# A change to a kernel

A Trainium2 kernel in raw Bass. Each change is traced through the code before it is run; then its result is given, and at the end why.

## The inputs

From the reference program:

~~~python
kernel_name = 'mk_decoder_preln_d2_seqx_r4_78df49'
~~~

The reference program's inputs, by name, type and shape:

~~~text
x: float32 [8, 256, 512]
ctx_2048: float32 [8, 256, 512]
mask_BxS2_ik0: int32 [8, 256]
L0_attn_w_qkv: float32 [1536, 512]
L0_attn_w_out: float32 [512, 512]
L0_attn_w_c1: float32 [128, 512]
L0_attn_w_c2: float32 [1, 128]
L0_xattn_Wq: float32 [512, 512]
L0_xattn_bq: float32 [512]
L0_xattn_Wk: float32 [512, 512]
L0_xattn_bk: float32 [512]
L0_xattn_Wv: float32 [512, 512]
L0_xattn_bv: float32 [512]
L0_xattn_Wo: float32 [512, 512]
L0_xattn_bo: float32 [512]
L0_xattn_ln_gamma: float32 [512]
L0_xattn_ln_beta: float32 [512]
L0_xattn_residual_scale: float32 []
L0_ffn_gate_weight: float32 [64, 512]
L0_ffn_Wg: float32 [64, 352, 512]
L0_ffn_Wu: float32 [64, 352, 512]
L0_ffn_Wd: float32 [64, 512, 352]
L0_ffn_Sg: float32 [704, 512]
L0_ffn_Su: float32 [704, 512]
L0_ffn_Sd: float32 [512, 704]
L1_attn_in_proj_w: float32 [1284, 512]
L1_attn_conv_w: float32 [768, 4]
L1_attn_conv_b: float32 [768]
L1_attn_dt_bias: float32 [4]
L1_attn_A_log: float32 [4]
L1_attn_D: float32 [4]
L1_attn_norm_w: float32 [512]
L1_attn_out_proj_w: float32 [512, 512]
L1_xattn_gamma: float32 []
L1_ffn_Wr: float32 [512, 8]
L1_ffn_br: float32 [8]
L1_ffn_W1: float32 [512, 2048]
L1_ffn_b1: float32 [2048]
L1_ffn_W2: float32 [2048, 512]
L1_ffn_b2: float32 [512]
L1_ffn_A1: float32 [8, 16, 512]
L1_ffn_B1: float32 [8, 2048, 16]
L1_ffn_A2: float32 [8, 16, 2048]
L1_ffn_B2: float32 [8, 512, 16]
~~~

## The kernel

This version passes the check below. Parts that the changes do not touch are left out, as marked.

~~~python
from contextlib import ExitStack
import numpy as np
import concourse.bass as bass
from concourse import mybir
ALU = mybir.AluOpType
ACT = mybir.ActivationFunctionType
AX = mybir.AxisListType
F32 = mybir.dt.float32
U32 = mybir.dt.uint32
I32 = mybir.dt.int32
F32R = mybir.dt.float32r
BF16 = mybir.dt.bfloat16
P = 128
NSEQ, S, D = 8, 256, 512
T = NSEQ * S
NT = S // P
KC = D // P
# ... lines 18 to 29 left out
E, M, TOPK = 64, 352, 6
# ... lines 31 to 38 left out
PRODUCTS = ((0, 0), (0, 1), (1, 0))
DROPPED = 1 << 15
TURN_SEMS = """
stats_ready rstd_ready normed_ready rowsT_psum colsT_ready dve_link pool_link attn_ready out_psum
resid_ready
""".split()
TURN_SEMS_1 = """
beta_added qk_proj qk_raw_ready rope_cos_ready rope_ready v_psum v_ready scores_psum lmin_ready
# ... lines 47 to 53 stand in the diff
act_sh_ready ahi_ready alo_ready down_psum shared_ready left_ready place_ready route_ready sel_ready pos_psum slot_ready route_init
hr_in0 hr_in1 xr_in0 xr_in1 so_out0 so_out1 rt_out0 rt_out1
""".split()
TURN_SEMS_3 = """
h_hi_ready h_lo_ready cx_hi_ready cx_lo_ready srec_ready recT_psum rec_ready
xbc_psum xbc_raw_ready conv_ready convtanh_ready xbc_ready z_psum ztanh_ready zs_ready dt_psum
# ... lines 60 to 66 stand in the diff
        self.nc, self.ctx, self.by_name, self.counts = nc, ctx, {}, {}
        shared = max(TURN_SEMS_1, TURN_SEMS_2, TURN_SEMS_3, key=len)
# ... lines 69 to 99 left out
def layernorm_stats(dve, sy, src, st, mv, before=None):
# ... lines 101 to 105 left out
def layernorm_apply(dve, sy, k, src, dst, mv, rstd):
    for j in range(NT):
        dve.wait_ge(sy["rstd_ready"], NT * k + j + 1)
        dve.tensor_scalar(dst[:, j, :], src[:, j, :], mv[:, j, 0:1], rstd[:, j:j + 1],
                          ALU.subtract, ALU.mult).then_inc(sy["normed_ready"], 1)
def layernorm_rows(dve, sy, k, src, dst, st, mv, rstd, before=None):
# ... lines 112 to 120 left out
    for kc in range(KC):
        ins = pe.transpose(bank[:, kc * P:(kc + 1) * P], src[:, j, kc * P:(kc + 1) * P], ident)
    return ins
def project_pe(pe, out, lhs_of, rhs_of, chunks=KC):
    for kc in range(chunks):
        ins = pe.matmul(out, lhs_of(kc), rhs_of(kc), start=(kc == 0), stop=(kc == chunks - 1))
    return ins
PER_SEQ = {"qk_proj": 2 * KC, "qk_raw_ready": 2 * KC, "rope_cos_ready": KC,
           "rope_ready": KC, "v_psum": NT, "v_ready": NT, "scores_psum": LPAIRS, "lmin_ready": LPAIRS,
           "probs_ready": 2 * LPAIRS, "probsT_psum": LPAIRS, "probsT_ready": LPAIRS, "pv_psum": KC, "lrec_ready": KC,
           "lrecT_psum": KC, "lrec_copied": KC, "attn_ready": KC, "out_psum": NT, "resid_ready": NT, "xk_psum": KC,
           "xk_ready": KC, "xv_psum": NT, "xv_ready": NT, "xq_psum": KC, "xq_ready": KC, "xs_psum": LPAIRS,
           "clipped_ready": 2 * LPAIRS, "xprobs_ready": LPAIRS, "xpv_psum": KC, "xrec_ready": 1, "xrecT_psum": 2,
           "xrec_copied": 2, "xattn_ready": 2, "delta_psum": NT, "delta_taken": NT, "clip_bounds": 1, "beta_added": 1}
def due(name, i, k):
    return i * PER_SEQ[name] + k
def shared_weights(nc, ctx, kept):
    def right(name, shape):
# ... lines 139 to 144 stand in the diff
    tiles["gamma"] = right("gamma", [P, D])
    tiles["norm"] = {n: right(n, shape) for n, shape in (("st", [P, NT, 6]), ("mv", [P, NT, 2]), ("ve", [P, NT]), ("rstd", [P, NT]))}
    right("slab", [P, 4 * PARTS + 6 * SEQ + NT * D])
    base, hi_lo = nc.sbuf_top, tuple(enumerate(("hi", "lo")))
    def view(name, at, shape, dt=F32):
        return nc.alloc_sbuf_tensor_at(name, [P] + shape, dt, offset=base + 4 * at)
    tiles["w_slot"] = [view(f"w_slot{b}", b * SLOT, [KC, 2, D], F32R) for b in range(2)]
    for i, n in enumerate(("w_out", "w_xk", "w_xv")):
        tiles[n] = view(n, 2 * SLOT + i * KC * D, [KC, D])
    rest = 2 * SLOT + 3 * KC * D
    tiles["ctxT"], tiles["hn"], tiles["xv"] = (view("ctxT", rest, [KC, S]), view("hn", rest + SEQ, [NT, D]),
                                               view("xv", rest + 2 * SEQ, [NT, D]))
    tiles["xn"], tiles["hr1"] = (view(n, 4 * PARTS + 6 * SEQ, [NT, D]) for n in ("xn", "hr1"))
    cols = 4 * PARTS
    tiles["gu2"] = [[view(f"{n}_{part}", (2 * i + j) * PARTS, [KC, MS], F32R) for j, part in hi_lo]
                    for i, n in enumerate(("sg", "su"))]
    tiles["h32"] = [view(f"hrT{b}", cols + b * SEQ, [KC, S]) for b in range(2)]
    tiles["hT2"] = {r: [view(f"hrT{r}_{part}", cols + (2 + 2 * i + j) * SEQ, [KC, S], F32R) for j, part in hi_lo]
                    for i, r in enumerate((0, 2))}
    WGU, XT, GATES = 2 * KC * M, KC * CAP, NM * CAP
    tiles["wd2"] = [[view(f"wd_{part}0", cols + j * DOWN, [NM, D], F32R) for j, part in hi_lo],
                    [view(f"wd_{part}1", 2 * WGU + j * DOWN, [NM, D], F32R) for j, part in hi_lo]]
    tiles["xT2"] = [[view(f"xT_{part}0", cols + 2 * DOWN + j * XT, [KC, CAP], F32R) for j, part in hi_lo],
# ... lines 168 to 173 left out
def first_experts(nc, kept, held):
    def right(name, shape, dt=F32):
        return kept.enter_context(nc.sbuf_tensor(name, shape, dt, side="right"))
# ... lines 177 to 199 left out
    for t, (c0, w) in enumerate(C_TILES):
# ... lines 201 to 206 left out
    for kc in range(KC):
# ... lines 208 to 233 left out
def phase1(nc, sy, const, dr, held, nseq=NSEQ):
    with ExitStack() as ctx:
        def sb(name, shape, dt=F32):
            return ctx.enter_context(nc.sbuf_tensor(name, shape, dt))
        w_slot, w_out = held["w_slot"], held["w_out"]
        w_x = {"k": held["w_xk"], "v": held["w_xv"], "o": sb("w_xo", [P, KC, D])}
# ... lines 240 to 245 left out
        hi = sb("hi", [P, NT])
# ... lines 247 to 249 left out
        hT2 = [sb(f"hT_{part}", [P, KC, S], F32R) for part in ("hi", "lo")]
        oT = sb("oT", [P, KC, S])
# ... lines 252 to 258 stand in the diff
        v, v_mid, xv = sb("v", [P, NT, D]), sb("v_mid", [P, D]), held["xv"]
        probs = sb("probs", [P, 3, 2, S])
# ... lines 261 to 266 left out
        xrec = recb[:, 0, :]
        st, mv, ve, rstd = (held["norm"][n] for n in ("st", "mv", "ve", "rstd"))
# ... lines 269 to 274 stand in the diff
            if u < XQ:
# ... lines 276 to 281 stand in the diff
            return 16 * (u // 2 + 1)
        def loaded(u, i):
# ... lines 284 to 290 left out
        def norm_delta(i):
            return 4 * i + (3 if i < last else 2)
# ... lines 293 to 298 left out
        def normed_out(i):
            return NT * (3 * i + (3 if i < last else 2))
# ... lines 301 to 304 left out
        def key_bank(i, c):
            return bank(7 if i >= 1 and c < 2 else 2 + c % 2)
# ... lines 307 to 313 stand in the diff
        @block.sync
        def _(sp):
# ... lines 316 to 320 left out
            def store(i):
                sp.wait_ge(sy["normed_ready"], normed_out(i) + NT)
                sp.dma_start(dr["normed_rows"][i].rearrange("(t p) d -> p t d", p=P), h[:]).then_inc(sy["rows_out"], 16)
                sp.dma_start(dr["mid"][i], x[:]).then_inc(sy["rows_out"], 16)
            def shift_values(i):
                sp.wait_ge(sy["v_ready"], due("v_ready", i, NT))
                sp.dma_start(v_mid[0:HALF, :], v[HALF:P, 0, :]).then_inc(sy["vs_in"], 16)
                sp.dma_start(v_mid[HALF:P, :], v[0:HALF, 1, :]).then_inc(sy["vs_in"], 16)
            def load_raw(u, n, end, sem):
                first = raw_piece(u, n)
                sp.dma_start(first if end == n + 1 else flat[("w_sg", "w_su", "w_sd")[u]][:, n * D:end * D],
                             dr["w_units"][:, u, n * D:end * D]).then_inc(sy[sem], 16)
            def store_unit(u):
                sp.wait_ge(sy["w_lo"], split_done(u, KC - 1))
# ... lines 335 to 349 left out
            for dst, src in ((rs, "rs"), (bk, "bk"), (bq, "bq"), (w_x["k"], "w_xk"), (w_x["v"], "w_xv"),
                             (w_out, "w_out"), (w_x["o"], "w_xo")):
                sp.dma_start(dst[:], dr[src]).then_inc(sy["w1b_in"], 16)
            for dst, rows in ((rows_bc[:, 0:2, :], slice(0, 2)), (gamma[:].unsqueeze(1), slice(2, 3)),
                              (rows_bc[:, 2:3, :], slice(3, 4))):
                sp.dma_start(dst, dr["rows_bc"][:, rows, :]).then_inc(sy["w1b_in"], 16)
            sp.dma_start(held["w_gate"][:], dr["w_gate"]).then_inc(sy["shared_in"], 16)
            for i in range(nseq):
                if i == 0:
# ... lines 359 to 361 left out
                    store_unit(XQ)
                else:
# ... lines 364 to 369 left out
                    load_unit(XQ)
                if i < last:
                    sp.wait_ge(sy["v_psum"], due("v_psum", i, NT))
                    if i == 0:
                        sp.wait_ge(sy["slot_a"], stored(V))
# ... lines 375 to 379 left out
                    load_ctx(i + 1)
                    sp.wait_ge(sy["xq_psum"], due("xq_psum", i, KC))
# ... lines 382 to 404 stand in the diff
            rstd_pool(pool, sy, norm_in(0), mv, ve, rstd, const["minus_half"])
            sy.link(pool, "pool_link", pool.memset(one_hot[:], 0.0))
# ... lines 407 to 416 left out
            for i in range(nseq):
# ... lines 418 to 434 left out
                if i == 0:
                    pool.wait_ge(sy["w1b_in"], n_late * 16)
# ... lines 437 to 444 left out
            for j in range(NT):
                cols = slice(j * P, (j + 1) * P)
                pool.wait_ge(sy["hrT0_hi"], j + 1)
                pool.tensor_tensor(cols2[1][:, :, cols], h32[0][:, :, cols], cols2[0][:, :, cols].bitcast(F32), ALU.subtract
                                   ).then_inc(sy["colsT_lo"], 1)
            sy.end_turn(pool, 0, 0, "pool_link")
        @block.scalar
        def _(act):
            def split_hi(u, n):
# ... lines 454 to 456 left out
                if u == XQ:
                    act.wait_ge(sy["w1b_in"], n_late * 16)
                else:
                    act.wait_ge(sy["wq_in" if u == Q else "w1_in"], 16 if u == Q else n_early * 16)
                act.activation(w_slot[u % 2][:, n, 0, :], raw_piece(u, n), ACT.Copy).then_inc(sy["w_hi"], 1)
# ... lines 462 to 467 left out
            def keys_copy(i, first, end):
                for c in range(first, end):
# ... lines 470 to 475 left out
            def copy_recips(i, c):
                act.wait_ge(sy["lrecT_psum"], due("lrecT_psum", i, c + 1))
                if c >= 2:
# ... lines 479 to 486 stand in the diff
            def shared_chunks_hi(first, end):
                for n in range(first, end):
                    for gu in range(2):
                        shared_hi(gu, n)
            def shared_rows(j):
                cols = slice(j * P, (j + 1) * P)
                act.wait_ge(sy["rowsT_psum"], turned_all + j + 1)
                act.activation(h32[0][:, :, cols], hr_bank[:, :].rearrange("p (c t) -> p c t", c=KC), ACT.Copy
                               ).then_inc(sy["colsT_ready"], 1)
                act.wait_ge(sy["colsT_ready"], turned_all + j + 1)
                act.activation(cols2[0][:, :, cols], h32[0][:, :, cols], ACT.Copy).then_inc(sy["hrT0_hi"], 1)
# ... lines 498 to 507 left out
            for i in range(nseq):
# ... lines 509 to 515 left out
                for n in range(LPAIRS):
# ... lines 517 to 528 left out
                        values_copy(i, 1)
                    if i == 0 and 2 <= n < 2 + KC:
                        split_hi(XQ, n - 2)
# ... lines 532 to 538 stand in the diff
                cols_copy(turned_attn(i))
                for c in range(KC):
                    act.wait_ge(sy["xq_psum"], due("xq_psum", i, c + 1))
                    act.activation(qk[:, c, :], bank(6 + c % 2)[:, 0:S], ACT.Identity, bias=bq[:, c:c + 1]
                                   ).then_inc(sy["xq_ready"], 1)
                for n in range(LPAIRS):
# ... lines 545 to 547 left out
                    if i < last and n in (0, LPAIRS - 1):
                        keys_copy(i + 1, n // (LPAIRS - 1), n // (LPAIRS - 1) + 1)
                    if i == last:
                        shared_opening(n)
                if i < last:
                    cols_copy(turned_in(i + 1))
                else:
                    shared_chunks_hi(2, 4)
                for half in range(2):
# ... lines 557 to 566 stand in the diff
            def rows_to_cols(src, normed, at):
                for j in range(NT):
                    pe.wait_ge(sy["normed_ready"], normed + j + 1)
                    transposes_pe(pe, ident, src, turned_bank(at, j), j).then_inc(sy["rowsT_psum"], 1)
            def products(out, lhs_of, rhs_of, order, first=0, end=3):
                for m in range(first, end):
                    lp, rp = order[m]
                    for kc in range(KC):
# ... lines 575 to 580 stand in the diff
            def weights_in(u, i, n):
                if i == 0:
                    pe.wait_ge(sy["w_lo"], split_done(u, n))
                elif n == KC - 1 or u != V:
                    pe.wait_ge(sy[f"slot_{'ab'[u % 2]}"], loaded(u, i))
            def keys(i, chunks):
                for c in chunks:
# ... lines 588 to 591 left out
                    if i >= 1 and c >= 2:
                        pe.wait_ge(sy["colsT_lo"], turned_in(i) + NT)
                    project_pe(pe, key_bank(i, c)[:, 0:S], lambda kc: w_x["k"][:, kc, c * P:(c + 1) * P],
# ... lines 595 to 604 left out
            def values(i, j):
# ... lines 606 to 608 left out
                products(bank(6 + j)[:, :], lambda p, kc: hT2[p][:, kc, j * P:(j + 1) * P],
                         lambda p, kc: w_slot[0][:, kc, p, :], PRODUCTS).then_inc(sy["v_psum"], 1)
# ... lines 611 to 637 left out
            def local_values(i, c):
                pe.wait_ge(sy["probsT_ready"], due("probsT_ready", i, 2 * c + 2))
                if c >= 2:
                    pe.wait_ge(sy["attn_ready"], due("attn_ready", i, c - 1))
                if c == 0:
                    pe.wait_ge(sy["vs_in"], 2 * 16 * (i + 1))
# ... lines 644 to 657 left out
            def cross_values(j):
                project_pe(pe, bank(2 + j)[:, :], lambda kc: ctxT[:, kc, j * P:(j + 1) * P],
                           lambda kc: w_x["v"][:, kc, :]).then_inc(sy["xv_psum"], 1)
            def cross_scores(i, n):
                if n >= 2:
                    pe.wait_ge(sy["clipped_ready"], due("clipped_ready", i, 2 * (n - 1)))
                for kt in range(NT):
                    for k in range(2):
                        rows = slice((2 * (n % 2) + k) * HD, (2 * (n % 2) + k + 1) * HD)
# ... lines 667 to 670 left out
            def cross_heads(i, c):
# ... lines 672 to 679 left out
                for kt in range(NT):
                    for r in range(HPC):
                        hh = c * HPC + r
                        ins = pe.matmul(bank(6)[r * HD:(r + 1) * HD, 0:S], one_hot[:, c, :],
                                        xprobs[:, (hh // 2) % 4, kt, hh % 2, :], start=(c == 0 and kt == 0),
                                        stop=(c == KC - 1 and kt == NT - 1), tile_position=(0, r * HD),
# ... lines 686 to 692 stand in the diff
            def shared_gate_up(n, gu):
                m, w = MS_CHUNKS[n]
                pe.wait_ge(sy["colsT_lo"], turned_all + NT)
                pe.wait_ge(sy["w_lo"], split_all + 2 * n + gu + 1)
                products(bank(2 + n)[0:w, gu * S:(gu + 1) * S], lambda p, kc: gu2[gu][p][:, kc, m:m + w],
                         lambda p, kc: cols2[p][:, kc, :], PRODUCTS)
            rows_to_cols(hn, normed_in(0), turned_in(0))
            for i in range(nseq):
                pe.wait_ge(sy["colsT_lo"], turned_in(i) + NT)
# ... lines 702 to 716 left out
                if i == 0:
                    pe.wait_ge(sy["w1b_in"], n_late * 16)
                    pe.wait_ge(sy["ctx_in"], 16)
                    pe.wait_ge(sy["init1"], 1)
# ... lines 721 to 730 stand in the diff
                weights_in(XQ, i, KC - 1)
                for c in range(2):
                    from_columns(bank(6 + c)[:, 0:S], XQ, c, 0, 2)
                pe.wait_ge(sy["colsT_lo"], turned_attn(i) + NT)
                for c in range(2):
                    from_columns(bank(6 + c)[:, 0:S], XQ, c, 2, 3).then_inc(sy["xq_psum"], 1)
                for c in range(2, KC):
                    pe.wait_ge(sy["xq_ready"], due("xq_ready", i, c - 1))
                    from_columns(bank(6 + c % 2)[:, 0:S], XQ, c).then_inc(sy["xq_psum"], 1)
                pe.wait_ge(sy["xq_ready"], due("xq_ready", i, KC))
                pe.wait_ge(sy["xv_ready"], due("xv_ready", i, NT))
                for n in range(LPAIRS + 2):
                    if n < LPAIRS:
                        cross_scores(i, n)
                    if i < last and n == 1:
                        pe.wait_ge(sy["ctx_in"], (i + 2) * 16)
                        keys(i + 1, (0,))
                    if i < last and n == LPAIRS + 1:
                        keys(i + 1, (1,))
                    if i == last and n in (1, 5):
# ... lines 751 to 754 left out
                if i < last:
# ... lines 756 to 763 left out
                        ins.then_inc(sy["xrecT_psum"], 1)
                if i < last:
# ... lines 766 to 775 stand in the diff
            def ln(ins):
                sy.link(dve, "dve_link", ins)
# ... lines 778 to 789 left out
            def take_delta(i, j):
                dve.wait_ge(sy["delta_psum"], due("delta_psum", i, j + 1))
# ... lines 792 to 797 left out
            def centred(i, j):
                dve.wait_ge(sy["stats_ready"], NT * norm_delta(i) + j + 1)
                ln(dve.scalar_tensor_tensor(out=h[:, j, :], in0=h[:, j, :], scalar=mv[:, j, 0:1],
                                            in1=gamma[:], op0=ALU.subtract, op1=ALU.mult))
# ... lines 802 to 814 left out
                                ).then_inc(sy["lrec_ready"], 1)
            def divide(i, c):
# ... lines 817 to 822 stand in the diff
                                  ).then_inc(sy["resid_ready"], 1)
                dve.wait_ge(sy["resid_ready"], due("resid_ready", i, j + 1))
            def split_lo(u, n):
                dve.wait_ge(sy["w_hi"], split_done(u, n))
                dve.tensor_tensor(w_slot[u % 2][:, n, 1, :], raw_piece(u, n), w_slot[u % 2][:, n, 0, :].bitcast(F32),
                                  ALU.subtract).then_inc(sy["w_lo"], 1)
            def shared_lo(at):
                (m, w), gu = MS_CHUNKS[at // 2], at % 2
                dve.wait_ge(sy["w_hi"], split_all + at + 1)
                dve.tensor_tensor(gu2[gu][1][:, :, m:m + w], held[("w_sg", "w_su")[gu]][:, :, m:m + w],
                                  gu2[gu][0][:, :, m:m + w].bitcast(F32), ALU.subtract).then_inc(sy["w_lo"], 1)
            def cols_lo(at):
                for j in range(NT):
                    cols = slice(j * P, (j + 1) * P)
                    dve.wait_ge(sy["colsT_ready"], at + j + 1)
                    dve.tensor_tensor(hT2[1][:, :, cols], turned_bank(at, j)[:, :].rearrange("p (c t) -> p c t", c=KC),
                                      hT2[0][:, :, cols].bitcast(F32), ALU.subtract).then_inc(sy["colsT_lo"], 1)
# ... lines 840 to 847 left out
            for i in range(nseq):
# ... lines 849 to 861 left out
                for n in range(LPAIRS + 2):
# ... lines 863 to 878 left out
                    if i == 0 and 3 <= n < 3 + KC:
                        split_lo(XQ, n - 3)
# ... lines 881 to 887 stand in the diff
                else:
                    dve.wait_ge(sy["rows_out"], i * 32)
# ... lines 890 to 898 left out
                if i < last:
# ... lines 900 to 902 left out
                for n in range(LPAIRS):
# ... lines 904 to 906 left out
                    for kt in range(NT):
                        dve.tensor_scalar(xprobs[:, n % 4, kt], bank_pair(2 * (n % 2))[:, :, kt * S:(kt + 1) * S],
                                          hi[:, kt:kt + 1], -SCORE_CLIP * ROOT_HD, ALU.min, ALU.max
                                          ).then_inc(sy["clipped_ready"], 1)
                    if i == last and n in SHARED_LO:
# ... lines 912 to 914 left out
                if i < last:
                    cols_lo(turned_in(i + 1))
                for half in range(2):
                    dve.wait_ge(sy["xrec_copied"], due("xrec_copied", i, half + 1))
# ... lines 919 to 924 stand in the diff
            for at in range(9, 2 * len(MS_CHUNKS)):
                shared_lo(at)
            take_delta(last, 1)
            sy.end_turn(dve, 0, 0, "dve_link")
def shared_expert(nc, sy, const, dr, held, first, nseq=NSEQ):
    with ExitStack() as ctx:
        def sb(name, shape, dt=F32):
            return ctx.enter_context(nc.sbuf_tensor(name, shape, dt))
        def parts(name, shape):
            return [sb(f"{name}_{part}", shape, F32R) for part in ("hi", "lo")]
        NM = len(MS_CHUNKS)
        CHUNKS = NM * nseq
        w_gate, raw = held["w_gate"], (held["w_sg"], held["w_su"])
# ... lines 938 to 970 left out
        ident, bank = const["ident"], const["bank"]
# ... lines 972 to 977 left out
        def in_cycle(g, phase, first=0):
# ... lines 979 to 993 left out
        def _(sp):
# ... lines 995 to 1042 left out
        def _(pool):
            def rows_lo(s, j):
                pool.wait_ge(sy["hThi_ready"], NT * s + j + 1)
                cols = slice(j * P, (j + 1) * P)
                pool.tensor_tensor(hT2[s % 3][1][:, :, cols], h32[s % 2][:, :, cols],
                                   hT2[s % 3][0][:, :, cols].bitcast(F32), ALU.subtract).then_inc(sy["hTlo_ready"], 1)
# ... lines 1049 to 1097 left out
        def _(act):
# ... lines 1099 to 1152 left out
        def _(pe):
# ... lines 1154 to 1235 left out
        def _(dve):
# ... lines 1237 to 1266 left out
            def act_lo(g):
                w = MS_CHUNKS[g % NM][1]
                dve.wait_ge(sy["ahi_ready"], g + 1)
                dve.tensor_tensor(a2[1][0:w, g % 3, :], a[0:w, g % 2, :], a2[0][0:w, g % 3, :].bitcast(F32),
                                  ALU.subtract).then_inc(sy["alo_ready"], 1)
# ... lines 1272 to 1350 left out
            for g in range(CHUNKS + 1):
# ... lines 1352 to 1379 left out
                if g in GATE_UP_AT:
                    gu = GATE_UP_AT.index(g)
                    dve.wait_ge(sy["wgu_hi"], gu + 1)
                    dve.tensor_tensor(first["wgu2"][1][:, gu], first["wgu"][0][:, gu],
                                      first["wgu2"][0][:, gu].bitcast(F32), ALU.subtract).then_inc(sy["wgu_lo"], 1)
# ... lines 1385 to 1392 left out
def phase2(nc, sy, const, dr, next_weights, held, first):
    with ExitStack() as ctx:
        def sb(name, shape, dt=F32):
            return ctx.enter_context(nc.sbuf_tensor(name, shape, dt))
        def parts(name, shape, b):
            return [sb(f"{name}_{part}{b}", shape, F32R) for part in ("hi", "lo")]
# ... lines 1399 to 1404 left out
        ident, bank = const["ident"], const["bank"]
# ... lines 1406 to 1417 left out
        def _(sp):
# ... lines 1419 to 1433 left out
        def _(pool):
# ... lines 1435 to 1448 left out
        def _(act):
# ... lines 1450 to 1463 left out
            def step(e, n, b, first, q):
# ... lines 1465 to 1489 left out
                for half in range(2):
                    act.dma_start(expert_out[bass.ds(e * CAP + P, SMALL), half * (D // 2):(half + 1) * (D // 2)],
                                  yo[b][half * SMALL:(half + 1) * SMALL, 1, 0:D // 2]).then_inc(sy[f"eout{b}"], 16)
# ... lines 1493 to 1496 left out
        def _(pe):
# ... lines 1498 to 1529 left out
        def _(dve):
# ... lines 1531 to 1550 left out
            def step(e, n, b, first, q):
# ... lines 1552 to 1558 left out
                for m, (m0, w) in enumerate(M_CHUNKS):
                    whole = P if first else w
                    g, hi, lo = bank(2 + m), aT2[b][0][0:whole, m, :], aT2[b][1][0:whole, m, :]
# ... lines 1562 to 1572 left out
                    dve.tensor_copy(hi, act[0:whole, m, :]).then_inc(sy["ehi_ready"], 1)
# ... lines 1574 to 1596 left out
FC = F // P
# ... lines 1598 to 1604 left out
def mixer_weights(nc, ctx, dr, rows):
    shapes = {"w_in": [P, KC, D + XBC + MH], "small": [P, 64], "w_mo": [P, KC, D]}
    tiles = {n: ctx.enter_context(nc.sbuf_tensor(n, shape, F32)) for n, shape in shapes.items()}
    loads = [(t[:], dr[n]) for n, t in tiles.items()]
    for b in range(2):
        tiles[f"slots{b}"] = ctx.enter_context(nc.sbuf_tensor(f"slots3{b}", [P, NT, 8], I32))
        tiles[f"wk{b}"] = ctx.enter_context(nc.sbuf_tensor(f"wk{b}", [P, NT, 8], F32))
        loads += [(tiles[f"slots{b}"][:], dr["slots"][b]), (tiles[f"wk{b}"][:], dr["route_w"][b])]
    for s in range(4):
        tiles[f"xn{s}"] = (rows[s] if s < len(rows) else
                           ctx.enter_context(nc.sbuf_tensor(f"xn3{s}", [P, NT, D], F32)))
# ... lines 1616 to 1619 left out
    def view(name, at, shape, dt=F32):
        return nc.alloc_sbuf_tensor_at(name, shape, dt, offset=base + 4 * at)
    fixed = 2 * D + KC * LE
    at = 2 * KC * S + 2 * fixed
# ... lines 1624 to 1633 left out
    for out, at in ((logits_T, lambda w, kc: w[:, 2 * D + kc * LE:2 * D + (kc + 1) * LE]),
                    (t1, lambda w, kc: w[:, kc * P:(kc + 1) * P])):
# ... lines 1636 to 1643 left out
def mixers(nc, sy, const, dr, tiles, rows, router_raw, opening, nseq=NSEQ):
    with ExitStack() as ctx:
        def sb(name, shape, dt=F32):
            return ctx.enter_context(nc.sbuf_tensor(name, shape, dt))
# ... lines 1648 to 1660 left out
        h2 = [[sb(f"h_{part}{b}", [P, NT, D], F32R) for part in ("hi", "lo")] for b in range(2)]
        cx2 = [[sb(f"cx_{part}{b}", [P, NT, D], F32R) for part in ("hi", "lo")] for b in range(2)]
# ... lines 1663 to 1684 left out
        ident, bank, bank_pair = const["ident"], const["bank"], const["bank_pair"]
# ... lines 1686 to 1712 left out
        def _(sp):
            def load_rows(s):
                sp.dma_start(xn[s % 4][:], dr["mid"][s]).then_inc(sy[f"x3_in{s // 2 % 2}"], 16)
            def load_routes(s):
                sp.dma_start(slots[s % 2][:], dr["slots"][s]).then_inc(sy["routes_in"], 16)
                sp.dma_start(wk[s % 2][:], dr["route_w"][s]).then_inc(sy["routes_in"], 16)
            def load_cx(s):
                sp.dma_start(cx[:], dr["ctx"][s]).then_inc(sy["cx_in"], 16)
            def load_cxT(s):
                sp.dma_start(cxT[s % 2][:], dr["ctxT"][s]).then_inc(sy["cxT_in"], 16)
# ... lines 1723 to 1728 left out
            for p in range(npair):
                first, second = 2 * p, 2 * p + 1
                if p + 1 < npair:
                    for s in (first, second):
                        sp.wait_ge(sy["yk_used"], GATHERS * (s + 1))
                        if s:
                            sp.wait_ge(sy["routes_in"], 32 * s)
# ... lines 1736 to 1768 left out
        def _(pool):
# ... lines 1770 to 1778 left out
            def gather(s, n):
# ... lines 1780 to 1782 left out
                elif n == 0:
                    pool.wait_ge(sy["routes_in"], 32 * (s - 1))
# ... lines 1785 to 1855 left out
        def _(act):
# ... lines 1857 to 1900 left out
            def context_high(s):
                act.wait_ge(sy["cx_in"], 16 * (s + 1))
# ... lines 1903 to 1929 left out
            def scaled(k):
                b, hd = (k // MH) % 2, k % MH
                act.wait_ge(sy["gated_norm"], k + 1)
                for j in range(NT):
                    head = y[b][:, j, hd * P:(hd + 1) * P]
                    ins = act.activation(head, head, ACT.Copy, scale=grstd[b][:, j * MH + hd:j * MH + hd + 1])
                    if hd == MH - 1:
                        ins.then_inc(sy["attn_ready"], 1)
# ... lines 1938 to 2028 left out
        def _(pe):
# ... lines 2030 to 2034 left out
            def turn_gated(s):
                b = s % 2
                for j in range(NT):
                    pe.wait_ge(sy["attn_ready"], NT * s + j + 1)
# ... lines 2039 to 2098 left out
            def project_out(s, j):
                b = s % 2
                pe.wait_ge(sy["colsT_ready"], 8 * (s // 2) + 4 + NT * (b + 1))
                project_pe(pe, bank(2 + 4 * b + j), lambda kc: hT[b][:, kc, j * P:(j + 1) * P],
                           lambda kc: w_mo[:, kc, :]).then_inc(sy["out_psum"], 1)
# ... lines 2104 to 2126 left out
            def returned(t):
# ... lines 2128 to 2130 left out
                if t % LH == 0:
                    pe.wait_ge(sy["cxT_in"], 32 * (s // 2 + 1))
# ... lines 2133 to 2229 left out
        def _(dve):
            def ln(ins):
                sy.link(dve, "dve_link", ins)
            def combine(s, j, k):
                if j == 0 and k == 0:
                    if s >= 4:
                        dve.wait_ge(sy[f"x3_in{s // 2 % 2}"], 32 * (s // 4))
                    if s >= 2:
                        dve.wait_ge(sy["routes_in"], 32 * (s - 1))
# ... lines 2239 to 2250 left out
            def apply(s, j, src, count):
                b = s % 2
                dve.wait_ge(sy["rstd_ready"], NT * count + j + 1)
                dve.tensor_scalar(h[b][:, j, :], src[:, j, :], mv[b][:, j, 0:1], rstd[b][:, j:j + 1],
                                  ALU.subtract, ALU.mult).then_inc(sy["normed_ready"], 1)
# ... lines 2256 to 2260 left out
            def time_steps(p):
                dve.wait_ge(sy["dt_psum"], 2 * p + 2)
                v, av, e, w, lnw, d, m, _, dt, da = (dts[:, k, :] for k in range(10))
# ... lines 2264 to 2266 left out
                count = p + 1
# ... lines 2268 to 2271 left out
                dve.wait_ge(sy["dtexp_ready"], count)
                dve.tensor_scalar(w, e, 1.0, None, ALU.add).then_inc(sy["dtone_ready"], 1)
                dve.wait_ge(sy["dtln_ready"], count)
# ... lines 2275 to 2333 left out
            def residual(s, j):
                b = s % 2
                dve.wait_ge(sy["out_psum"], NT * s + j + 1)
# ... lines 2337 to 2343 left out
            def next_apply(j):
                dve.wait_ge(sy["rstd_ready"], NT * 2 * nseq + j + 1)
                dve.tensor_scalar(xn[0][:, j, :], xn[0][:, j, :], mv[0][:, j, 0:1], rstd[0][:, j:j + 1],
                                  ALU.subtract, ALU.mult).then_inc(sy["normed_ready"], 1)
# ... lines 2348 to 2491 left out
def lora_ffn(nc, sy, const, dr, rows, opening, norms, nseq=NSEQ):
    with ExitStack() as ctx:
        def sb(name, shape, dt=F32):
            return ctx.enter_context(nc.sbuf_tensor(name, shape, dt))
        def parts(name, shape):
            return [sb(f"{name}_{part}", shape, F32R) for part in ("hi", "lo")]
# ... lines 2498 to 2502 left out
        xin, xo = rows
# ... lines 2504 to 2515 left out
        ident, bank = const["ident"], const["bank"]
        last = nseq * FC
# ... lines 2518 to 2535 left out
        def _(sp):
# ... lines 2537 to 2550 left out
            for s in range(nseq):
                for f in range(FC):
# ... lines 2553 to 2564 left out
                    if f == 4:
# ... lines 2566 to 2569 left out
                        sp.dma_start(xo[:], dr["mixed"][s]).then_inc(sy["f_xo_in"], 16)
# ... lines 2571 to 2575 left out
        def _(pool):
# ... lines 2577 to 2588 left out
        def _(act):
# ... lines 2590 to 2672 left out
        def _(pe):
# ... lines 2674 to 2688 left out
            def turn_masks(s, j):
                pe.wait_ge(sy["f_mrow"], NT * s + j + 1)
# ... lines 2691 to 2733 left out
            def lora_out(s):
                pe.wait_ge(sy["f_t2m_lo"], s + 1)
                for j in range(NT):
# ... lines 2737 to 2739 left out
                    ins.then_inc(sy["f_y"], 1)
# ... lines 2741 to 2773 left out
        def _(dve):
# ... lines 2775 to 2791 left out
            def choose(s, j):
# ... lines 2793 to 2803 left out
                ins.then_inc(sy["f_mrow"], 1)
            def masked(s):
# ... lines 2806 to 2808 left out
                dve.tensor_tensor(mf[:, 1, :], mf[:, 1, :], mf[:, 0, :], ALU.subtract).then_inc(sy["f_m"], 1)
# ... lines 2810 to 2813 left out
            def up_lo(f):
                dve.wait_ge(sy["f_up_hi"], f + 1)
                dve.tensor_tensor(up2[1][:, f, :], up_raw[:, f % RAW, :], up2[0][:, f, :].bitcast(F32),
                                  ALU.subtract).then_inc(sy["f_up_lo"], 1)
# ... lines 2818 to 2821 left out
            def w2_lo(g):
                dve.wait_ge(sy["f_w2_hi"], g + 1)
                dve.tensor_tensor(w22[1][:, g % LAG, :], w2_raw[:, g % RAW, :], w22[0][:, g % LAG, :].bitcast(F32),
                                  ALU.subtract).then_inc(sy["f_w2_lo"], 1)
# ... lines 2826 to 2829 left out
            def mix_lo(g):
                dve.wait_ge(sy["f_mix_hi"], g + 1)
                dve.tensor_tensor(mix2[1][:, g % LAG, :], mixf[:, g % LAG, :], mix2[0][:, g % LAG, :].bitcast(F32),
                                  ALU.subtract).then_inc(sy["f_mix_lo"], 1)
# ... lines 2834 to 2848 left out
            def out(s):
                for j in range(NT):
                    dve.wait_ge(sy["f_y"], NT * s + j + 1)
                    dve.tensor_tensor(xo[:, j, :], xo[:, j, :], bank(6 + j), ALU.add).then_inc(sy["f_out_ready"], 1)
# ... lines 2853 to 2892 left out
def constants(nc, sy, ctx):
# ... lines 2894 to 2897 left out
    last = ctx.enter_context(nc.sbuf_tensor("last_token", [P, E], F32))
    tri_lt = ctx.enter_context(nc.sbuf_tensor("tri_lt", [P, P], F32))
    ones = ctx.enter_context(nc.sbuf_tensor("ones", [P, P], F32))
    with nc.Block() as block:
        @block.gpsimd
        def _(pool):
# ... lines 2904 to 2916 left out
def program(nc, dr, phases=(1, 2, 3), nseq=NSEQ):
    with ExitStack() as ctx:
        sy = Sync(nc, ctx)
# ... lines 2920 to 2936 left out
        with ExitStack() as carried:
            rows = [carried.enter_context(nc.sbuf_tensor(f"xn3{b}", [P, NT, D], F32)) for b in range(2)]
            router_raw = carried.enter_context(nc.sbuf_tensor("router_raw", [P, KC * LE], F32))
            opening = ffn_opening(nc)
            with ExitStack() as held:
                tiles, loads = mixer_weights(nc, held, dr, rows)
# ... lines 2943 to 3010 left out
    dr = {n: nc.dram_tensor(f"in_{n}_dram", a.shape, mybir.dt.from_np(a.dtype), kind="ExternalInput").ap()
          for n, a in arrays.items()}
# ... lines 3013 to 3016 left out
~~~

## The check

Each version is built for the chip and then run in the instruction-level simulator with its race detector on. The run must end, and the outputs must be finite and agree with the reference within bounds. A version can fail by a data race, a semaphore race, a deadlock, NaN or inf, wrong values, a read of memory that it has not written, or a refusal by the build. The simulator fills memory that was never written with NaN and refuses most reads of bytes that still belong to an earlier tile.

## Change 1, to the kernel above

~~~diff
--- before.py
+++ after.py
@@ -47,7 +47,7 @@
 probs_ready probsT_psum probsT_ready pv_psum lrec_ready lrecT_psum lrec_copied xk_psum xk_ready xv_psum
 xv_ready xq_psum xq_ready xs_psum clipped_ready xprobs_ready xpv_psum xrec_ready xrecT_psum xrec_copied
 xattn_ready delta_psum delta_taken clip_bounds rs_ready shared_in init1 x_in ctx_in mask_in rows_out
-wq_in w_hi w_lo vs_in slot_a slot_b colsT_lo hrT0_hi
+wq_in w_hi w_lo vs_in oT_hi oT_lo slot_a slot_b colsT_lo hrT0_hi
 """.split()
 TURN_SEMS_2 = """
 hThi_ready hTlo_ready sd_hi sd_lo router_psum negmax_router exp_router gate_psum tanh_ready
@@ -60,7 +60,7 @@
 dtabs_ready dtexp_ready dtone_ready dtln_ready dA_ready tri_ready bc_psum decay_psum decay_ready
 w_ready xrows_psum xrows_ready xdt_ready y_psum gated_ready sumsq_ready gated_norm
 s_psum smin_ready sexp_ready sT_psum sT_act sT_dve ret_psum x_out_ready yk_used
-routes_in cx_in cxT_in yk0_in0
+routes_in cx_in cxT_in yk0_in0 f_y f_mrow
 """.split()
 class Sync:
     def __init__(self, nc, ctx):
@@ -139,6 +139,9 @@
         return kept.enter_context(nc.sbuf_tensor(name, shape, F32, side="right"))
     shapes = {"w_sg": [P, KC, MS], "w_su": [P, KC, MS], "w_sd": [P, len(MS_CHUNKS), D], "hr0": [P, NT, D]}
     tiles = {n: right(n, shape) for n, shape in shapes.items()}
+    at = nc.sbuf_top
+    tiles["w_o2"] = {n: [nc.alloc_sbuf_tensor_at(f"w_{n}_{part}", [P, KC, D], F32R, offset=at + 4 * (2 * i + j) * KC * D)
+                         for j, part in enumerate(("hi", "lo"))] for i, n in enumerate(("xo", "out"))}
     tiles["w_gate"] = ctx.enter_context(nc.sbuf_tensor("w_gate", [P, KC, E], F32))
     tiles["so"] = [right(f"so{b}", [P, NT, D]) for b in range(2)]
     SLOT, SEQ, PARTS, NM, DOWN = KC * 2 * D, KC * S, KC * MS, len(M_CHUNKS), len(M_CHUNKS) * D
@@ -252,7 +255,10 @@
         arena = sb("arena", [P, 4096])
         qk_raw = arena[:, 0:2 * KC * S].rearrange("p (c s) -> p c s", c=2 * KC)
         wmask = arena[:, 2048:2048 + S]
+        qk_at = nc.sbuf_base
         qk = sb("qk", [P, 2 * KC, S])
+        oT2 = [nc.alloc_sbuf_tensor_at(f"oT_{part}", [P, KC, S], F32R, offset=qk_at + 4 * j * KC * S)
+               for j, part in enumerate(("hi", "lo"))]
         xkT = sb("xkT", [P, KC, S])
         cosq, sinq = sb("cosq", [P, 2, S]), sb("sinq", [P, 2, S])
         swap = [p ^ 1 for p in range(HD)]
@@ -269,6 +275,8 @@
         ident, bank, bank_pair = const["ident"], const["bank"], const["bank_pair"]
         last = nseq - 1
         Q, K, V, XQ = range(4)
+        w_o2, W_RAW = held["w_o2"], {"out": w_out, "xo": w_x["o"]}
+        OUT_PARTS, XO_PARTS = ((0, 2), (2, 3), (3, 4)), ((0, 2), (2, 4))
         flat = {n: held[n][:].rearrange("p a b -> p (a b)") for n in ("w_sg", "w_su", "w_sd")}
         NP = KC * D
         def raw_piece(u, n):
@@ -276,6 +284,12 @@
                 return flat[("w_sg", "w_su", "w_sd")[u]][:, n * D:(n + 1) * D]
             return (flat["w_sg"][:, NP:NP + D], flat["w_su"][:, NP:NP + D], flat["w_sd"][:, NP:NP + D],
                     flat["w_sd"][:, NP + D:NP + 2 * D])[n]
+        def in_parts(i):
+            return 0 < i < last
+        def out_part(i, k):
+            return (i - 1) * (len(OUT_PARTS) + len(XO_PARTS)) + k
+        def xo_part(i, k):
+            return out_part(i, len(OUT_PARTS) + k)
         def split_done(u, n):
             return KC * u + n + 1
         def stored(u):
@@ -307,7 +321,7 @@
         def turned_bank(at, j):
             return bank(2 + j if at and at % (2 * NT) == 0 else j)
         gu2, h32, cols2 = held["gu2"], held["h32"], held["hT2"][0]
-        turned_all, split_all = NT * 2 * nseq, 4 * KC
+        turned_all, split_all = NT * 2 * nseq, 4 * KC + 4
         hr_bank, SHARED_LO = bank(7), (1, 2, 4, 6)
         n_early, n_late = 5, KC + 10
         block = ctx.enter_context(nc.Block())
@@ -382,23 +396,25 @@
                     if i == 0:
                         sp.wait_ge(sy["slot_b"], stored(XQ))
                     load_unit(K)
-                if i == 2:
-                    sp.wait_ge(sy["rows_out"], i * 32)
+                else:
+                    sp.wait_ge(sy["delta_psum"], due("delta_psum", i - 1, NT))
+                    sp.wait_ge(sy["rows_out"], (i - 1) * 32)
+                    for n in ("w_sg", "w_su"):
+                        sp.dma_start(held[n][:], dr[n]).then_inc(sy["shared_in"], 16)
                     sp.dma_start(held["hr0"][:], dr["normed_rows"][0].rearrange("(t p) d -> p t d", p=P)
                                  ).then_inc(sy["shared_in"], 16)
-                    for n in ("w_sg", "w_su"):
-                        sp.dma_start(held[n][:], dr[n]).then_inc(sy["shared_in"], 16)
                     n_full = MS // P
                     sp.dma_start(held["w_sd"][:, 0:n_full, :],
                                  dr["w_sd"][0:n_full * P].rearrange("(c p) n -> p c n", p=P)
-                                 ).then_inc(sy["shared_in"], 16)
+                                 ).then_inc(sy["w1b_in"], 16)
                     sp.dma_start(held["w_sd"][0:MS - n_full * P, n_full, :], dr["w_sd"][n_full * P:MS]
-                                 ).then_inc(sy["shared_in"], 16)
+                                 ).then_inc(sy["w1b_in"], 16)
             sp.wait_ge(sy["resid_ready"], due("resid_ready", last, NT))
             sp.dma_start(held["hr1"][:], dr["normed_rows"][1].rearrange("(t p) d -> p t d", p=P)
                          ).then_inc(sy["shared_in"], 16)
             sp.wait_ge(sy["rows_out"], last * 32)
-            sp.wait_ge(sy["shared_in"], 7 * 16)
+            sp.wait_ge(sy["shared_in"], 5 * 16)
+            sp.wait_ge(sy["w1b_in"], (n_late + 2) * 16)
             sy.clear_turn(sp, 0, 0)
         @block.gpsimd
         def _(pool):
@@ -479,8 +495,20 @@
                     act.wait_ge(sy["attn_ready"], due("attn_ready", i, c - 1))
                 act.activation(rec[:, c % 2, :], bank(4 + c % 2)[:, S:2 * S], ACT.Copy
                                ).then_inc(sy["lrec_copied"], 1)
+            def out_weights_hi(n, half):
+                act.wait_ge(sy["w_lo"], split_done(XQ, KC - 1))
+                kcs = slice(2 * half, 2 * half + 2)
+                act.activation(w_o2[n][0][:, kcs, :], W_RAW[n][:, kcs, :], ACT.Copy).then_inc(sy["w_hi"], 1)
+            def attended_hi(i, part):
+                c0, end = OUT_PARTS[part]
+                act.wait_ge(sy["attn_ready"], due("attn_ready", i, end))
+                act.activation(oT2[0][:, c0:end, :], oT[:, c0:end, :], ACT.Copy).then_inc(sy["oT_hi"], 1)
+            def crossed_hi(i, part):
+                c0, end = XO_PARTS[part]
+                act.wait_ge(sy["xattn_ready"], due("xattn_ready", i, part + 1))
+                act.activation(oT2[0][:, c0:end, :], oT[:, c0:end, :], ACT.Copy).then_inc(sy["oT_hi"], 1)
             def shared_hi(gu, n):
-                act.wait_ge(sy["shared_in"], 6 * 16)
+                act.wait_ge(sy["shared_in"], 4 * 16)
                 m, w = MS_CHUNKS[n]
                 act.activation(gu2[gu][0][:, :, m:m + w], held[("w_sg", "w_su")[gu]][:, :, m:m + w], ACT.Copy
                                ).then_inc(sy["w_hi"], 1)
@@ -532,7 +560,12 @@
                     if n in (5, 7):
                         copy_recips(i, (n - 5) // 2)
                 copy_recips(i, 2)
+                if in_parts(i):
+                    attended_hi(i, 0)
                 copy_recips(i, 3)
+                if in_parts(i):
+                    attended_hi(i, 1)
+                    attended_hi(i, 2)
                 if i == 0:
                     act.wait_ge(sy["w1b_in"], n_late * 16)
                     keys_copy(0, 0, KC)
@@ -557,10 +590,17 @@
                     act.wait_ge(sy["xrecT_psum"], due("xrecT_psum", i, half + 1))
                     act.activation((cosq, sinq)[half][:].rearrange("p c s -> p (c s)"), bank(half)[:, :], ACT.Copy
                                    ).then_inc(sy["xrec_copied"], 1)
+                if in_parts(i):
+                    for part in range(len(XO_PARTS)):
+                        crossed_hi(i, part)
                 if i < last:
                     keys_copy(i + 1, 2, KC)
                 else:
                     shared_chunks_hi(4, len(MS_CHUNKS))
+                if i == 0:
+                    for n in ("out", "xo"):
+                        for half in range(2):
+                            out_weights_hi(n, half)
             sy.end_turn(act, 0, 0)
         @block.tensor
         def _(pe):
@@ -575,6 +615,9 @@
                         ins = pe.matmul(out, lhs_of(lp, kc), rhs_of(rp, kc), start=(m == 0 and kc == 0),
                                         stop=(m == 2 and kc == KC - 1))
                 return ins
+            def out_products(out, n, j, first, end):
+                return products(out[:, :], lambda p, kc: oT2[p][:, kc, j * P:(j + 1) * P],
+                                lambda p, kc: w_o2[n][p][:, kc, :], PRODUCTS, first, end)
             def from_columns(out, u, c, first=0, end=3):
                 return products(out, lambda p, kc: w_slot[u % 2][:, c, p, kc * P:(kc + 1) * P],
                                 lambda p, kc: hT2[p][:, kc, :], ((0, 0), (1, 0), (0, 1)), first, end)
@@ -686,7 +729,7 @@
                                         skip_group_check=True)
                 ins.then_inc(sy["xpv_psum"], 1)
             def shared_turn(j):
-                pe.wait_ge(sy["shared_in"], 6 * 16)
+                pe.wait_ge(sy["shared_in"], 4 * 16)
                 if j:
                     pe.wait_ge(sy["colsT_ready"], turned_all + j)
                 transposes_pe(pe, ident, held["hr0"], hr_bank, j).then_inc(sy["rowsT_psum"], 1)
@@ -721,10 +764,20 @@
                     keys(0, range(KC))
                     pe.wait_ge(sy["xk_ready"], due("xk_ready", 0, KC))
                 cross_values(0)
-                pe.wait_ge(sy["attn_ready"], due("attn_ready", i, KC))
-                for j in range(NT):
-                    project_pe(pe, bank(4 + j)[:, :], lambda kc: oT[:, kc, j * P:(j + 1) * P],
-                               lambda kc: w_out[:, kc, :]).then_inc(sy["out_psum"], 1)
+                if in_parts(i):
+                    pe.wait_ge(sy["w_lo"], split_done(XQ, KC - 1) + 2)
+                    pe.wait_ge(sy["attn_ready"], due("attn_ready", i, KC))
+                    pe.wait_ge(sy["oT_hi"], out_part(i, len(OUT_PARTS)))
+                    for j in range(NT):
+                        out_products(bank(4 + j), "out", j, 0, 2)
+                        if j == 0:
+                            pe.wait_ge(sy["oT_lo"], out_part(i, len(OUT_PARTS)))
+                        out_products(bank(4 + j), "out", j, 2, 3).then_inc(sy["out_psum"], 1)
+                else:
+                    pe.wait_ge(sy["attn_ready"], due("attn_ready", i, KC))
+                    for j in range(NT):
+                        project_pe(pe, bank(4 + j)[:, :], lambda kc: oT[:, kc, j * P:(j + 1) * P],
+                                   lambda kc: w_out[:, kc, :]).then_inc(sy["out_psum"], 1)
                 cross_values(1)
                 rows_to_cols(h, normed_attn(i), turned_attn(i))
                 pe.wait_ge(sy["colsT_ready"], turned_attn(i) + NT)
@@ -766,10 +819,19 @@
                     keys(i + 1, range(2, KC))
                 else:
                     shared_gate_up(0, 1)
-                pe.wait_ge(sy["xattn_ready"], due("xattn_ready", i, 2))
-                for j in range(NT):
-                    project_pe(pe, bank(6 + j)[:, :], lambda kc: oT[:, kc, j * P:(j + 1) * P],
-                               lambda kc: w_x["o"][:, kc, :]).then_inc(sy["delta_psum"], 1)
+                if in_parts(i):
+                    pe.wait_ge(sy["w_lo"], split_done(XQ, KC - 1) + 4)
+                    pe.wait_ge(sy["oT_hi"], xo_part(i, len(XO_PARTS)))
+                    for j in range(NT):
+                        out_products(bank(6 + j), "xo", j, 0, 2)
+                        if j == 0:
+                            pe.wait_ge(sy["oT_lo"], xo_part(i, len(XO_PARTS)))
+                        out_products(bank(6 + j), "xo", j, 2, 3).then_inc(sy["delta_psum"], 1)
+                else:
+                    pe.wait_ge(sy["xattn_ready"], due("xattn_ready", i, 2))
+                    for j in range(NT):
+                        project_pe(pe, bank(6 + j)[:, :], lambda kc: oT[:, kc, j * P:(j + 1) * P],
+                                   lambda kc: w_x["o"][:, kc, :]).then_inc(sy["delta_psum"], 1)
             sy.end_turn(pe, 0, 0)
         @block.vector
         def _(dve):
@@ -817,6 +879,15 @@
                 dve.wait_ge(sy["lrec_copied"], due("lrec_copied", i, c + 1))
                 dve.tensor_tensor(oT[:, c, :], bank(4 + c % 2)[:, 0:S], rec[:, c % 2, :], ALU.mult
                                   ).then_inc(sy["attn_ready"], 1)
+            def low_part(count, c0, end):
+                dve.wait_ge(sy["oT_hi"], count)
+                dve.tensor_tensor(oT2[1][:, c0:end, :], oT[:, c0:end, :], oT2[0][:, c0:end, :].bitcast(F32), ALU.subtract
+                                  ).then_inc(sy["oT_lo"], 1)
+            def out_weights_lo(k, n, half):
+                dve.wait_ge(sy["w_hi"], split_done(XQ, KC - 1) + k + 1)
+                kcs = slice(2 * half, 2 * half + 2)
+                dve.tensor_tensor(w_o2[n][1][:, kcs, :], W_RAW[n][:, kcs, :], w_o2[n][0][:, kcs, :].bitcast(F32),
+                                  ALU.subtract).then_inc(sy["w_lo"], 1)
             def residual(i, j):
                 dve.wait_ge(sy["out_psum"], due("out_psum", i, j + 1))
                 dve.tensor_tensor(x[:, j, :], xn[:, j, :], bank(4 + j)[:, :], ALU.add
@@ -881,7 +952,12 @@
                     if n in (6, 8):
                         divide(i, (n - 6) // 2)
                 divide(i, 2)
+                if in_parts(i):
+                    low_part(out_part(i, 1), *OUT_PARTS[0])
                 divide(i, 3)
+                if in_parts(i):
+                    for part in (1, 2):
+                        low_part(out_part(i, part + 1), *OUT_PARTS[part])
                 if i == 0:
                     dve.wait_ge(sy["w1b_in"], n_late * 16)
                     dve.tensor_scalar(rs[:], rs[:], 0.0, 0.3, ALU.max, ALU.min).then_inc(sy["rs_ready"], 1)
@@ -919,6 +995,12 @@
                     dve.tensor_tensor(oT[:, 2 * half:2 * half + 2, :].rearrange("p c s -> p (c s)"),
                                       bank(4 + half)[:, :], (cosq, sinq)[half][:].rearrange("p c s -> p (c s)"),
                                       ALU.mult).then_inc(sy["xattn_ready"], 1)
+                if in_parts(i):
+                    for part in range(len(XO_PARTS)):
+                        low_part(xo_part(i, part + 1), *XO_PARTS[part])
+                if i == 0:
+                    for k in range(4):
+                        out_weights_lo(k, ("out", "xo")[k // 2], k % 2)
             for at in range(4, 9):
                 shared_lo(at)
             take_delta(last, 0)
~~~

### Trace

1. The hunks, in order.
- Semaphore lists: `oT_hi oT_lo` join phase 1; `f_y f_mrow` join the third list.
- `shared_weights`: four F32R views `w_o2` of [P, 4, 512], placed from `nc.sbuf_top` after `hr0`.
- `oT2`: two F32R views [P, 4, 256] laid over `qk`.
- Helpers `OUT_PARTS`, `XO_PARTS`, `in_parts`, `out_part`, `xo_part`; `split_all` goes from 16 to 20.
- SP: the loads of `w_sg`, `w_su`, `hr0`, `w_sd` move from `i == 2` to `i == last`; the `w_sd` loads move to `w1b_in`; the final waits change.
- ACT: `out_weights_hi`, `attended_hi`, `crossed_hi`; the `shared_in` wait drops from 96 to 64.
- PE: `out_products` into banks 4, 5 and 6, 7 for sequences 1 to 6; `shared_turn` waits for 64.
- DVE: `low_part`, `out_weights_lo`.

2. Shapes and legality. `w_o2` spans 4 × 8192 = 32768 bytes per partition, over the four tiles just allocated on the right side. `hr0` is 4096 bytes and `w_sd` is `len(MS_CHUNKS)` × 2048 bytes. `MS` is left out, so the fit cannot be summed. `raw_piece` reads `w_sd` up to `NP + 2 * D` = 3072 floats and `w_sg`, `w_su` up to 2560 each. That gives at least 4096 + 12288 + 2 × 10240 = 36864 bytes, which covers 32768. `oT2` spans 2 × 4096 bytes, exactly `qk` ([P, 8, 256] fp32): hi is chunks 0 to 3, lo is chunks 4 to 7. ACT copies and DVE subtracts write F32R in SBUF from SBUF operands, with no DMA cast and no PSUM input. Each matmul has 512 output columns, one bank.

3. Counts on `w_hi` and `w_lo`. `split_done(XQ, 3)` = 4·3 + 3 + 1 = 16. The four `out_weights_hi` raise `w_hi` to 17..20, and `out_weights_lo` k waits for 17 + k, matching the order out/0, out/1, xo/0, xo/1 on both engines. PE waits for `w_lo` ≥ 18 before "out" and ≥ 20 before "xo". The shared splits start at `split_all + at + 1` = 21. The counts line up.

4. May `w_o2` be written over the raw pieces? `out_weights_hi` waits for `w_lo` ≥ 16, so every `split_lo` read of `raw_piece` has completed; each of those waited on `w_hi`, so the `split_hi` reads have too. `store_unit` is partly left out. Its wait on `w_lo` fits a store of the split slot, but its source is not printed. The raw `w_out` and `w_xo` are covered by `act.wait_ge(sy["w1b_in"], n_late * 16)` at i = 0.

5. Counts on `oT_hi` and `oT_lo`, five per sequence. For i = 1, `out_part` gives 1, 2, 3 and `xo_part` gives 4, 5. For i = 3 they give 11..13 and 14, 15; for i = 6, 26..30. PE waits for 3 and 5 at i = 1, and for 28 and 30 at i = 6. `attended_hi(i, 0)` waits for `attn_ready` 4i + 2, which comes from `divide(i, 1)` inside the DVE loop. DVE then runs `divide(2)`, `low_part(1)`, `divide(3)`. `divide(3)` needs `copy_recips(i, 3)`, which ACT issues after `attended_hi(i, 0)`, and that one needs nothing later than `divide(1)`. No cycle forms.

6. `oT2` over `qk`, self-attention. Are the score matmuls done reading `qk`? `attended_hi(i, 0)` stands after ACT's loop over all `LPAIRS`, which produces `probs_ready` from the scores; the waits inside that loop are left out. MATMULs complete in program order, as the Trainium skill page "PSUM — Partial Sum Buffer" states, so a wait on the last `scores_psum` covers them all. The later write `act.activation(qk[:, c, :], ...)` waits on `xq_psum`, a matmul issued after the "out" products, so the reads of hi are complete. DVE's reads of hi precede `oT_lo`, on which PE waited. That side closes on `xq_psum`.

7. `oT2` over `qk`, cross-attention. `crossed_hi` waits for `xattn_ready`, which follows `xrec_copied`, `xrecT_psum` and therefore the cross scores on PE. Is `oT` rewritten while `low_part` of the "out" half still reads it? The writer waits for `xrec_copied`, downstream of PE's `oT_lo` wait, which orders it. The next rope writes into `qk` follow `qk_proj` of sequence i + 1, matmuls issued after the "xo" products. The rope lines themselves are left out.

8. PSUM groups. `out_products(..., 0, 2)` sets `start` at m = 0, kc = 0, and `(2, 3)` continues in the same bank with nothing between. PRODUCTS (0,0) and (0,1) use hi of `oT2` only; (1,0) uses lo, after the `oT_lo` wait. For "xo" the direct `xattn_ready` wait is removed, but `oT_hi` ≥ `xo_part(i, 2)` implies it through `crossed_hi(i, 1)`.

9. The moved loads at i = 7. `delta_psum` ≥ `due(.., 6, 2)` = 14 means the last "xo" product has completed, so all PE reads of `w_o2` are over before the DMAs overwrite it. The ACT and DVE writes of `w_o2` are ordered earlier through `w_lo` ≥ 20. `shared_in` counts `w_gate`, `w_sg`, `w_su`, `hr0` = 64, then `hr1` = 80, matching 4 × 16 and 5 × 16. Can `hr1` help meet the wait for 64? It is issued after `resid_ready` of sequence 7 only, while `shared_hi` waits in `shared_opening` on ACT and `shared_turn` in PE's own loop, both during the cross scores, after that point. The old code had the same shape at 96 of 112, with loads issued at i = 2; that earlier issue is no semaphore order either. Now the loads are issued at i = 7, so the time gap is shorter. The Trainium skill page "DMA: Bandwidth & Descriptors" warns that DMAs in flight on one semaphore can fill each other's count. No printed wait puts `shared_in` ≥ 64 before the `hr1` issue, so this exposure stays open. `w1b_in` reaches (14 + 2) × 16 = 256; its waits for 224 are passed at i = 0, upstream of `delta_psum` 14.

10. The `hr0` load reads `normed_rows[0]`. The old wait was `rows_out` ≥ 64 at i = 2: both stores of sequences 0 and 1, everything issued. The new wait is (7 − 1) × 32 = 192. DVE waits for `rows_out` ≥ i × 32 in sequence i, just after the divides, so `store(i - 1)` is issued during SP's trip i. The old SP wait of i × 32 at this very spot could only be met if `store(i - 1)` is issued before it. So at i = 7 `store(6)` is already in flight, heading for 224, and 192 is an intermediate value. Can different increments meet it? DVE passed `rows_out` ≥ 192 in sequence 6 before writing `h`. `store(6)` waits on `normed_ready` produced after that, so its increments are ordered after the count reached 192, when only stores 0 to 5 existed. The value 192 has one meaning, and it includes the store of sequence 0.

11. Weighing. The counts of steps 3, 5 and 9 agree, and the aliases close on `w_lo` ≥ 16, `xq_psum` and `delta_psum` ≥ 14. No fault certain on every schedule appears. The one open point is `shared_in` at 64, which the `hr1` increments could help fill: if `hr1` completes while any of the three large loads is pending, a semaphore race would be reported. Those loads are issued once sequence 6 ends and have the whole self-attention of sequence 7 to land before `hr1` is issued, so the overlap should not occur. The riskiest new access is the DMA of `w_sg`, `w_su`, `hr0` and `w_sd` over `w_o2`, closed by `sp.wait_ge(sy["delta_psum"], due("delta_psum", i - 1, NT))`. The forecast is a pass, with a semaphore race on `shared_in` as the likeliest alternative.

Verdict before the run: it passes the check (chance of passing: 62 in 100).

### Result

The version failed with a semaphore race.

~~~text
SemaphoreRace: PE (I-6524) waits for semaphore $144 shared_in >= 64, which can be met by SP (I-339) (incremented it to 32), SP (I-340) (incremented it to 48), SP (I-341) (incremented it to 64) and also by SP (I-340) (incremented it to 48), SP (I-341) (incremented it to 64), SP (I-345) (incremented it to 80): on hardware the wait may pass after either.
~~~

## Trying a fix

Step 9 found this: I-345 is the `hr1` load, whose increment to 80 can replace I-339's (`w_sg`) in the PE wait for `shared_in` >= 64. SP must see 64 before issuing `hr1`; one wait there also covers ACT's `shared_hi`.

~~~diff
--- before.py
+++ after.py
@@ -411,4 +411,5 @@
                                  ).then_inc(sy["w1b_in"], 16)
             sp.wait_ge(sy["resid_ready"], due("resid_ready", last, NT))
+            sp.wait_ge(sy["shared_in"], 4 * 16)
             sp.dma_start(held["hr1"][:], dr["normed_rows"][1].rearrange("(t p) d -> p t d", p=P)
                          ).then_inc(sy["shared_in"], 16)
~~~

Before `hr1` only `w_gate`, `w_sg`, `w_su` and `hr0` raise `shared_in`, so 64 needs all four, and the increment to 80 is ordered after those that the waits counted. The new wait needs only DMAs already issued, so it adds no deadlock, and no count changes. What remains is a fault hidden behind this one, such as an alias of `w_o2` or `oT2` resting on left-out lines. A pass is likelier. Chance of passing: 82 in 100.

The patched version passed the check.

The passing run confirms that the race is gone and shows no second fault; the patched version was not run on a chip. The patch cures it: `hr1` is issued only after the four earlier loads have landed. It gives up the overlap of `hr1` with any of them still pending. A semaphore of its own for `hr1`, if one can be freed for it, with the final SP waits adjusted, would be another place to mend.

## Why change 1 failed

The Trainium skill page "DMA: Bandwidth & Descriptors" gives the rule: a later DMA's early engine completions can fill the count. A chip could be harmed (not run): eight engines with four increments and eight with two give 48, plus 16 from `w_gate`, with part of `hr0` missing. Before the change, later SP DMAs awaited through `vs_in` and the slot semaphores likely protected these lines.

The trace in hindsight. Step 9 left the exposure open, and step 11 then dismissed it on timing: the loads "have the whole self-attention of sequence 7 to land before `hr1` is issued, so the overlap should not occur." It assumed that a race is reported only if `hr1` actually completes first. The message shows the values rising in order and objects anyway, because nothing orders the `hr1` issue after the PE wait or behind the full count. The printed SP tail showed this: between the three loads and `hr1` stand two `w_sd` loads and one wait, on `resid_ready`.

Step 9 also equated old and new code ("no semaphore order either") without asking what trips 3 to 7 put between the old loads and `hr1`. Step 11's "issued once sequence 6 ends" is only a lower bound: the block follows `load_unit(XQ)` of trip 7. The counts of steps 2, 3, 5 and 9 recount correctly, and the patched version passed with that one wait added.

To carry over. When DMAs that share a semaphore are moved, check every wait for a value below the final total: each later DMA on that semaphore must be issued only after a wait that implies the value was reached. A long time gap is not such an order.
